# A change to a kernel

A Trainium2 kernel in raw Bass. Each change is traced through the code before it is run; then its result is given, and at the end why.

## The inputs

The reference program's inputs, by name, type and shape:

~~~text
x: float32 [16, 224, 512]
ctx_1024: float32 [16, 750, 512]
L0_attn_wq: float32 [512, 512]
L0_attn_aq: float32 [16, 512]
L0_attn_bq: float32 [512, 16]
L0_attn_wk: float32 [512, 512]
L0_attn_ak: float32 [16, 512]
L0_attn_bk: float32 [512, 16]
L0_attn_wv: float32 [512, 512]
L0_attn_av: float32 [16, 512]
L0_attn_bv: float32 [512, 16]
L0_attn_wo: float32 [512, 512]
L0_attn_ao: float32 [16, 512]
L0_attn_bo: float32 [512, 16]
L0_xattn_sa_wq: float32 [512, 512]
L0_xattn_sa_bq: float32 [512]
L0_xattn_sa_wk: float32 [512, 512]
L0_xattn_sa_bk: float32 [512]
L0_xattn_sa_wv: float32 [512, 512]
L0_xattn_sa_bv: float32 [512]
L0_xattn_ln1_g: float32 [512]
L0_xattn_ln1_b: float32 [512]
L0_xattn_ca_wq: float32 [512, 512]
L0_xattn_ca_bq: float32 [512]
L0_xattn_ca_wk: float32 [512, 512]
L0_xattn_ca_bk: float32 [512]
L0_xattn_ca_wv: float32 [512, 512]
L0_xattn_ca_bv: float32 [512]
L0_xattn_ln2_g: float32 [512]
L0_xattn_ln2_b: float32 [512]
L0_xattn_fc1_w: float32 [512, 2048]
L0_xattn_fc1_b: float32 [2048]
L0_xattn_fc2_w: float32 [2048, 512]
L0_xattn_fc2_b: float32 [512]
L0_xattn_ln3_g: float32 [512]
L0_xattn_ln3_b: float32 [512]
L0_ffn_w1: float32 [2048, 512]
L0_ffn_b1: float32 [2048]
L0_ffn_w2: float32 [512, 2048]
L0_ffn_b2: float32 [512]
~~~

## The kernel

This version passes the check below. Parts that the changes do not touch are left out, as marked.

~~~python
from contextlib import ExitStack
import math
import concourse.bass as bass
from concourse import mybir
ALU = mybir.AluOpType
ACT = mybir.ActivationFunctionType
AX = mybir.AxisListType
F32 = mybir.dt.float32
F16 = mybir.dt.float16
BF16 = mybir.dt.bfloat16
P = 128
D = 512
DC = D // P
T = 224
HD = 32
GH = P // HD
G = D // P
TILES = (0, T - P)
S_X, S_WEIGHT = 4.0, 16.0
S_STACK = S_X * S_WEIGHT
S_ACT = 16.0
# ... lines 22 to 24 left out
S_QK = S_STACK * S_STACK
ROOT = math.sqrt(HD)
EXP_SCALE = 1.0 / (S_QK * ROOT)
# ... lines 28 to 31 left out
VW = 2 * HD + 1
ST_RING = 3
FF = 2048
# ... lines 35 to 49 stand in the diff
                 "S2 k0a splitc0 E1 S3 k0b norm S4 V0 q k1a M0 k1b V1 M1 spill S5 apply x0 x1 stack V2 V3 V4 M2 "
                 "S6 S7 V5 row v0a M3 S8 E0 v0b M4 S9 V6 V7 V8 S10 M5 S11 v1 M6 loadc0 S0 V9 V10 V11 M7 S1",
                 "E1 q M0 S2 S3 V0 c0 splitc1 k0a M1 S4 c1 k0b k1a M2 S5 V1 k1b row V2 S6 V3 M3 V4 S7 S8 v0a V5 M4 E0 "
                 "S9 v0b V6 M5 S10 spill S11 V7 v1 V8 M6 S0 V9 stack loadc1 V10 S1 V11 M7",
                 "E1 S2 S3 q V0 c2 V1 row V2 splitc2 c3 M0 S4 k1a M1 loadc2 S5 k1b M2 S6 S7 V3 V4 V5 k0a E0 M3 S8 k0b "
# ... lines 55 to 81 left out
def wait(eng, sem, value):
    if not isinstance(value, int) or value > 0:
        eng.wait_ge(sem, value)
def wait_apart(eng, sem, value, passed):
    wait(eng, sem, value)
# ... lines 87 to 137 left out
class Preparation:
    def __init__(self, sem, small, pieces, memory, sums):
        self.pieces, self.sums_at = pieces, sums
        self.loaded, self.stored = [sem("loaded0"), sem("loaded1")], [sem("stored0"), sem("stored1")]
        self.scaled, self.done, self.summed = sem("scaled"), sem("done"), sem("summed")
        self.sums_stored, self.sums_in, self.mean_step = sem("sums_stored"), sem("sums_in"), sem("mean_step")
        self.rows = memory[:, 0:2048].rearrange("p (s n) -> p s n", s=2)
# ... lines 145 to 147 left out
        self.loads, self.stores = {0: [], 1: []}, {0: [], 1: []}
# ... lines 149 to 199 left out
    def vector(self, dve, m):
# ... lines 201 to 203 left out
        if self.pieces[k][0] == "sum":
            column = self.pieces[k][2]
            dve.wait_ge(self.loaded[k % 2], self.loads[k % 2][k // 2] + 16)
# ... lines 207 to 217 left out
    def gpsimd(self, pool, m):
        k = m - 1
        if not 0 <= k < len(self.pieces) or self.pieces[k][0] in ("sum", "mean"):
            return
        place = k % 2
        rows, steps = self.rows[:, place, :], 2 * (self.worked(k)[1] - 1)
        pool.wait_ge(self.loaded[place], self.loads[place][k // 2] + 16)
        wait(pool, self.stored[place], self.stores[place][k // 2])
        if self.pieces[k][0] == "split":
            pool.tensor_scalar(rows, rows, self.pieces[k][4], 1.0, ALU.mult, ALU.mult).then_inc(self.scaled, 1)
            pool.wait_ge(self.scaled, steps + 1)
            pool.tensor_scalar(self.hi[:, place, :], rows, 1.0, 1.0, ALU.mult, ALU.mult).then_inc(self.scaled, 1)
            pool.wait_ge(self.scaled, steps + 2)
            pool.tensor_tensor(self.lo[:, place, :], rows, self.hi[:, place, :], ALU.subtract).then_inc(self.done, 1)
        else:
            which = self.pieces[k][2]
            pool.wait_ge(self.mean_step, 3)
            pool.tensor_scalar(rows, rows, self.inverse[:, which:which + 1], MAGIC, ALU.mult, ALU.add
                               ).then_inc(self.scaled, 1)
            pool.wait_ge(self.scaled, steps + 1)
            pool.tensor_scalar(rows, rows, -MAGIC, 1.0, ALU.add, ALU.mult).then_inc(self.scaled, 1)
            pool.wait_ge(self.scaled, steps + 2)
            pool.tensor_scalar(self.hi[:, place, :], rows, 1.0, -1.0, ALU.min, ALU.max
                               ).then_inc(self.done, 1)
class Memory:
    def __init__(self, nc, st):
        def sb(name, shape, dt=F32):
            return st.enter_context(nc.sbuf_tensor(f"at_{name}", shape, dt))
        self.sb = sb
# ... lines 247 to 257 left out
        self.x_parts = early[0:T // 2, 3072:4096].bitcast(F16).rearrange("p (t i d) -> p t i d", i=2, t=2)
        self.c_parts = prep[:, 0:3072].bitcast(F16).rearrange("p (c i d) -> p c i d", i=2, d=D)
# ... lines 260 to 270 left out
        def stack(flat, keys):
# ... lines 272 to 276 left out
        self.cross_stacks = [stack(flat, 6 * KC_CROSS) for flat in (
            first[:, 6144:8092].bitcast(F16), second[:, 3008:4956].bitcast(F16),
            stacks[:, 3896:7792], stacks[:, 0:3896])]
        self.cross_values = [value(flat, KC_CROSS, 6) for flat in (
# ... lines 281 to 286 stand in the diff
        self.o_sum = sb("o_sum", [P, 2, GH, HD])
        self.rden = sb("rden", [P, 2, 2, GH])
        self.o = self.o_flat[:, :].rearrange("p (b t d) -> p b t d", b=2, t=2)
        self.yn_flat = sb("yn", [P, 2 * D])
        self.z, self.yn, self.y = sb("z", [P, 2, D]), self.yn_flat[:, :].rearrange("p (t d) -> p t d", t=2), sb("y", [P, 2, D])
# ... lines 292 to 297 left out
        self.v_bias, self.gain, self.shift = sb("v_bias", [P, D]), sb("gain", [P, D]), sb("shift", [P, D])
# ... lines 299 to 322 left out
        layer, last = self.jobs[self.number[job] - 2]
        return layer.released(*last)
class Signals:
    def __init__(self, sem):
        self.x_rows_in = [sem("x_rows_in0"), sem("x_rows_in1")]
# ... lines 328 to 330 left out
        self.stacked = [sem("stacked0"), sem("stacked1")]
        self.mrow_in = [sem("mrow_in0"), sem("mrow_in1")]
# ... lines 333 to 338 stand in the diff
        self.ve_done, self.rstd_done = sem("ve_done"), sem("rstd_done")
        self.yn_done, self.stored = sem("yn_done"), sem("stored")
# ... lines 341 to 343 left out
        self.c_rows_in = [sem(f"c_rows_in{n}") for n in range(3)]
        self.x_hi_done, self.x_split, self.c_hi_done, self.c_split = (
            sem("x_hi_done"), sem("x_split"), sem("c_hi_done"), sem("c_split"))
        self.slots_set, self.rows_clear = sem("slots_set"), sem("rows_clear")
        self.xt_in, self.ct_in = [sem("xt_in0"), sem("xt_in1")], [sem("ct_in0"), sem("ct_in1")]
        self.b_cols_in, self.b_cols_done = sem("b_cols_in"), sem("b_cols_done")
class Attention:
    STACK_DMAS = 4
    def __init__(self, nc, signals, index, tag, mem, jobs, x_in, kv_in, x_out, w, biases, norm, before):
        self.index, self.tag, self.mem, self.jobs, self.before = index, tag, mem, jobs, before
        self.x_in, self.kv_in, self.x_out, self.w, self.biases, self.norm = x_in, kv_in, x_out, w, biases, norm
        self.NB = x_in.shape[0]
        self.b0, self.b_end = index * self.NB, (index + 1) * self.NB
        self.cross, self.causal = kv_in is not None, before is None
# ... lines 358 to 360 left out
        self.KC = self.KT // self.NCH
        self.QTILES = (2 if self.cross else 1) * GH
        self.PAIRS = self.NCH // 2 * GH
# ... lines 364 to 367 left out
        self.tile0, self.pair0 = (0, 0) if before is None else (before.tile_end, before.pair_end)
        self.tile_end = self.tile0 + G * self.NB * self.QTILES
        self.pair_end = self.pair0 + G * self.NB * self.PAIRS
        sb = mem.sb
        self.mx, self.mrow = mem.mx[1 if self.cross else 0], mem.mrow
        self.stats, self.mv, self.ve, self.rstd = mem.stats, mem.mv, mem.ve, mem.rstd
        self.spill = nc.dram_tensor(f"{tag}_spill", [2, P, 2 * T + 2 * self.KT], F16).ap()
        s = signals
        if biases is not None:
            self.b_cols, self.b_cols_done = sb(f"{tag}_b_cols", [P, 2, G]), s.b_cols_done
        self.x_rows_in, self.x_res_in, self.spilled, self.stacked, self.mrow_in = (
            s.x_rows_in, s.x_res_in, s.spilled, s.stacked, s.mrow_in)
# ... lines 380 to 385 stand in the diff
        self.w_in, self.z_done, self.res_done = s.w_in, s.z_done, s.res_done
        self.yg_done, self.y_done, self.v_bias_in, self.gain_in = s.yg_done, s.y_done, s.v_bias_in, s.gain_in
        self.c_rows_in, self.slots_set, self.rows_clear = s.c_rows_in, s.slots_set, s.rows_clear
        self.xt_in, self.ct_in = s.xt_in, s.ct_in
        self.x_hi_done, self.x_split, self.c_hi_done, self.c_split = s.x_hi_done, s.x_split, s.c_hi_done, s.c_split
# ... lines 391 to 405 left out
        if kind in self.ALL_JOBS and n != "first half":
            self.jobs.add(self, (kind, b, g), not self.by_scalar(kind), kind not in self.UNSPLIT_JOBS)
    def halves_of(self, kind, b, g):
        if kind in self.HALVED:
# ... lines 410 to 415 left out
        for kind in self.UNIT_JOBS:
# ... lines 417 to 426 left out
    def pair(self, b, g, n):
        return self.pair0 + (G * (b - self.b0) + g) * self.PAIRS + n
# ... lines 429 to 435 left out
        return self.stacks[self.place(b, g)][:, :, T:]
    def vs(self, b, g):
# ... lines 438 to 443 stand in the diff
        if self.by_scalar(kind):
            return self.proj_hi, self.hi_index[kind, b, g] + 1
        return self.proj_free, self.free_index[kind, b, g] + 1
    def inputs_in(self, b, kind):
        if not self.cross:
            return [self.released("x1", b, 0)]
        turn = (b - self.b0) // 2 + 1
# ... lines 451 to 463 left out
    def destination(self, kind, b, g, part):
        mem, KC, NCH, KT = self.mem, self.KC, self.NCH, self.KT
        if kind in ("x0", "x1"):
            k = int(kind[1])
            return mem.xt[:, b % 2, part, 2 * k:2 * k + 2, :], P, 2 * T, dict(c=2)
        if kind in ("ot0", "ot1"):
# ... lines 470 to 494 left out
        return S_X if kind[0] in "xo" else 1.0
    def parts_of(self, kind, b, g, bank):
        hi, lo, ps = self.destination(kind, b, g, 0)[0], self.destination(kind, b, g, 1)[0], self.source(kind, b, g, bank)
        if self.biases is None or kind[0] not in "qk":
# ... lines 499 to 505 left out
    def sync(self, sp, kind, b, g, n):
        mem, before = self.mem, self.before
        if kind == "load":
            if before is not None:
                sp.wait_ge(self.stored, 32 * (b - self.NB + 1))
            if b >= 2 and self.back(b, 2).cross:
                sp.wait_ge(self.x_split, b - 1 - self.b0)
            elif b >= 2:
                sp.wait_ge(self.proj_full, self.full_index["x1", b - 2, 0] + 1)
            for t, q0 in enumerate(TILES):
                rows, q0 = (T // 2, t * T // 2) if self.cross else (P, q0)
                sp.dma_start(mem.x_rows[0:rows, b % 2, t, :], self.x_in[b - self.b0, q0:q0 + rows, :]
                             ).then_inc(self.x_rows_in[b % 2], 16)
        elif kind == "load c":
            if b == self.b0:
                sp.wait_ge(self.rows_clear, 1)
            wait(sp, self.c_split, 3 * (b - self.b0 - 1) + n + 1 if b > self.b0 else 0)
            rows = self.kv_in[b - self.b0]
            if n < 2:
                two = rows[2 * n * P:(2 * n + 2) * P, :].rearrange("(c p) d -> p c d", p=P)
# ... lines 526 to 530 left out
        elif self.cross and kind in ("x0", "x1"):
# ... lines 532 to 538 left out
        elif self.cross and kind in self.IN_JOBS:
# ... lines 540 to 594 left out
        for rows, chunks, at in tiles:
# ... lines 596 to 607 left out
    def project(self, pe, kind, b, g, bank, n, halves):
        mem, w, KC, KT = self.mem, self.w_part, self.KC, self.KT
# ... lines 610 to 627 left out
        for w0, rows, t0, nt, at in wanted:
# ... lines 629 to 633 left out
    def tensor(self, pe, kind, b, g, n):
        mem, QTILES, HALF = self.mem, self.QTILES, self.HALF
        KC, KT, NCH = self.KC, self.KT, self.NCH
        if kind in self.ALL_JOBS:
# ... lines 638 to 643 left out
            if kind in ("x0", "x1"):
                if kind == "x0":
                    pe.wait_ge(self.x_rows_in[b % 2], 32 * (b // 2 + 1))
# ... lines 647 to 649 left out
            elif kind in ("ot0", "ot1"):
                pe.wait_ge(self.o_done, self.no(b, G - 1, 1, 1))
# ... lines 652 to 677 left out
        elif kind == "max":
# ... lines 679 to 681 left out
            if self.cross or n == 0 and g == 0 and b == self.b0:
                wait(pe, self.max_done, self.tile(b, g, n))
# ... lines 684 to 688 left out
            else:
                wait(pe, self.max_done, self.tile(b, g, n) - 1)
# ... lines 691 to 703 left out
        elif kind == "scores":
            qs, ks = self.qs(b, g), self.ks(b, g)
            if n == 0:
# ... lines 707 to 714 stand in the diff
                first = self.causal and c > 0
                q0, at = (c * KC if self.causal else 0), (c - c0) * T
                if first:
                    pe.matmul(mem.ps_st[0:KC, bank, at:at + T], mem.mask_eye[0:KC, 0:KC], mem.mask_k[:, c, :],
# ... lines 719 to 721 left out
                if self.causal and not first:
                    last = pe.matmul(mem.ps_st[0:KC, bank, at:at + KC], mem.mask_eye[0:KC, 0:KC],
                                     mem.mask_k[:, c, 0:KC], start=False, stop=True)
            last.then_inc(self.st_full, 1)
        elif kind == "values":
            vs = self.vs(b, g)
            if n % HALF == 0:
# ... lines 729 to 735 stand in the diff
                    at = (c - c0) * T + q0
                    both = [(mem.p_hi[0:KC, n % 4, at:at + P], VW), (mem.p_lo[0:KC, n % 4, at:at + P], HD + 1)]
                    for k, (left, cols) in enumerate(both if c == 0 else both[::-1]):
# ... lines 739 to 743 left out
    def scalar(self, act, kind, b, g, n):
        mem, HALF = self.mem, self.HALF
        if n == "first half":
            return
        if kind in self.ALL_JOBS and self.by_scalar(kind):
            act.wait_ge(self.proj_full, self.full_index[kind, b, g] + 1)
            wait(act, self.mrow_in[g % 2], 16 * ((G * b + g) // 2))
            act.activation(self.mrow[:, g % 2, :], mem.ps_proj[0:GH, self.jobs.bank(kind, b, g), 0:T], ACT.Copy, bias=LIFT,
                           scale=-1.0 / S_QK).then_inc(self.proj_hi, 1)
        elif kind in self.ALL_JOBS and kind not in self.UNSPLIT_JOBS:
            if kind[0] in "qk" and kind == self.first_stacked(b, g):
                wait(act, self.spilled[g % 2], 16 * ((G * b + g) // 2))
# ... lines 756 to 764 left out
        elif kind == "scores":
            m = self.pair(b, g, n)
            act.wait_ge(self.st_full, m + 1)
# ... lines 768 to 774 stand in the diff
                wait(act, self.osum_done, self.no(b, g, 1, -1))
                wait(act, self.rden_done, self.no(b, g, 1, -1))
            act.copy(mem.o_raw[:, g % 2, :, 2 * VW * n:2 * VW * (n + 1)], mem.ps_pv).then_inc(self.pv_evac, 1)
    def vector(self, dve, kind, b, g, n):
        mem, before = self.mem, self.before
        if n == "first half":
            return
        if kind in self.ALL_JOBS and not self.by_scalar(kind):
            bank = self.jobs.bank(kind, b, g)
            if kind[0] == "y":
                t = int(kind[1])
                dve.wait_ge(self.proj_full, self.full_index[kind, b, g] + 1)
                if t == 0:
                    wait(dve, self.yn_done, 2 * b)
                    dve.wait_ge(self.x_res_in[b % 2], 32 * (b // 2 + 1))
                dve.scalar_tensor_tensor(mem.z[:, t, :], mem.ps_proj[:, bank, :], 1.0 / S_STACK, mem.x_res[:, b % 2, t, :],
                                         ALU.mult, ALU.add).then_inc(self.proj_free, 1)
            elif kind == "row":
                dve.wait_ge(self.proj_full, self.full_index[kind, b, g] + 1)
                wait(dve, self.mrow_in[g % 2], 16 * ((G * b + g) // 2))
                dve.tensor_scalar(self.mrow[:, g % 2, :], mem.ps_proj[0:GH, bank, 0:T], -1.0 / S_QK, LIFT,
                                  ALU.mult, ALU.add).then_inc(self.proj_free, 1)
# ... lines 797 to 804 left out
        elif kind == "max":
# ... lines 806 to 809 left out
                dve.tensor_reduce(self.mx[:, at, t, h:h + 1], mem.ps_qk[:, :, 0:self.KT // 2], AX.XY, ALU.max
                                  ).then_inc(self.max_done, 1)
# ... lines 812 to 818 stand in the diff
        elif kind == "evacuate" and n == 1:
            dve.wait_ge(self.pv_evac, self.no(b, g, 2, 2))
            wait(dve, self.o_done, self.no(b, g, 1, -1))
            dve.reciprocal(mem.rden[:, g % 2, :, :].unsqueeze(3), self.o_view(g, HD, HD + 1)).then_inc(self.rden_done, 1)
        elif kind == "norm":
# ... lines 824 to 829 left out
            wait(dve, self.yn_done, 2 * b)
# ... lines 831 to 833 left out
        elif kind == "set slot":
            if g >= 2:
                dve.wait_ge(self.pv_done, before.pair_end)
# ... lines 837 to 844 left out
        elif kind == "apply":
            dve.wait_ge(self.rstd_done, b + 1)
            if self.norm is None:
                wait(dve, self.stored, 32 * b)
            else:
                wait(dve, self.y_done, b - self.NB)
            for t in range(2):
                dve.tensor_scalar((mem.y if self.norm is None else mem.yn)[:, t, :], mem.z[:, t, :], self.mv[:, t, 0:1],
                                  self.rstd[:, t:t + 1], ALU.subtract, ALU.mult).then_inc(self.yn_done, 1)
# ... lines 854 to 881 stand in the diff
            wait(pool, self.o_done, u)
            pool.tensor_tensor(mem.o_sum[:, :, :, :], self.o_view(g, 0, HD), self.o_view(g, HD + 1, VW), ALU.add
# ... lines 884 to 892 left out
            pool.tensor_tensor(out, mem.o_sum[:, :, :, :],
                               mem.rden[:, g % 2, :, :].unsqueeze(3).to_broadcast([P, 2, GH, HD]),
                               ALU.mult).then_inc(self.o_done, 1)
# ... lines 896 to 902 left out
            if g == G - 1 and not self.has_wo:
                pool.wait_ge(self.o_done, u + 1)
                pool.wait_ge(self.res_done, b - self.NB + 1)
                wait(pool, self.yn_done, 2 * b)
# ... lines 907 to 912 left out
            pool.tensor_tensor(self.rstd[:, :], self.ve[:, :], mem.neghalf[:, :], ALU.pow).then_inc(self.rstd_done, 1)
        elif kind == "apply" and self.norm is not None:
# ... lines 915 to 923 stand in the diff
class FeedForward:
    ROWS = 2 * P
    FC, FB = FF // P, FF // 512
    def __init__(self, sem, mem, jobs, cross, x_in, x_skip, x_out, fc1, fc2, bit1, bit2, bit_biases, norm, b1_cols, b2_in,
                 w_mean):
        self.mem, self.jobs, self.cross = mem, jobs, cross
# ... lines 930 to 932 left out
        self.last = self.NB - 1
        self.fc1, self.fc2, self.bit1, self.bit2, self.bit_biases, self.norm = fc1, fc2, bit1, bit2, bit_biases, norm
# ... lines 935 to 941 left out
        self.x_rows_in = [sem("x_rows_in0"), sem("x_rows_in1")]
        self.skip_in, self.skip_done, self.stored = sem("skip_in"), sem("skip_done"), sem("stored")
# ... lines 944 to 955 left out
        self.counts, self.at, self.g_index = dict.fromkeys(self.STEPS, 0), {}, {}
    def views(self, mem):
# ... lines 958 to 965 left out
        self.full = mem.masks[:, 1024:2048].rearrange("p (i n) -> p i n", i=2)
# ... lines 967 to 981 left out
        at = 0
        def carve(*shape):
            nonlocal at
            n = math.prod(shape)
            part = small[:, at:at + n]
# ... lines 987 to 995 left out
    def step(self, b):
        def of(kind, at, tiles=(0, 1), n=0):
            return self, kind, at, tiles, n
        now, late, later, soon = 0 <= b < self.NB, 0 <= b - 1 < self.NB, 0 <= b - 2 < self.NB, b + 1 < self.NB
# ... lines 1000 to 1053 left out
        yield from (of(kind, 0) for kind in ("norm5", "apply5", "x5", "x_scale", "x_round", "xq in"))
# ... lines 1055 to 1071 left out
        if kind in self.F_JOBS:
            if n == 0:
                self.jobs.take_bank(self, (kind, b, 0))
        elif kind in self.G_JOBS:
# ... lines 1076 to 1094 left out
    def sync(self, sp, kind, b, tiles, n):
        cross = self.cross
# ... lines 1097 to 1121 left out
        elif kind == "load":
            if b < 2:
                sp.wait_ge(cross.x_split, cross.NB)
            else:
                sp.wait_ge(self.z_done, 2 * (b - 1))
            sp.wait_ge(cross.stored, 32 * (cross.b0 + (self.ROWS * (b + 1) - 1) // T + 1))
            for t in range(2):
                sp.dma_start(self.x_rows[:, b % 2, t, :], self.x_in[b, t * P:(t + 1) * P, :]).then_inc(self.x_rows_in[b % 2], 16)
# ... lines 1130 to 1142 left out
        elif kind == "hq in":
            for t in tiles:
                sp.wait_ge(self.h_dve, self.done("h_dve", "h_round", b, t))
                wait(sp, self.d_full, 2 * (b - 1) + t + 1 if b > 0 else 0)
                sp.dma_start(self.hqt[:, :, t * P:(t + 1) * P], self.hq[t], transpose=True).then_inc(self.hqt_in[t], 16)
        elif kind == "apply6":
            for t in tiles:
                sp.wait_ge(self.y_dve, self.done("y_dve", kind, b, t))
                sp.dma_start(self.x_out[b, t * P:(t + 1) * P, :], self.y[:, t, :]).then_inc(self.stored, 16)
    def tensor(self, pe, kind, b, tiles, n):
        mem, ROWS, FB, FC = self.mem, self.ROWS, self.FB, self.FC
        if kind in self.F_JOBS:
# ... lines 1155 to 1158 left out
            if j < 2:
                if j == 0:
                    pe.wait_ge(self.x_rows_in[b % 2], 32 * (b // 2 + 1))
# ... lines 1162 to 1179 left out
        elif kind in self.C0_PARTS or kind == "c1":
            t, chunks = tiles[0], range(FC)
            if t == 0:
                part, size = self.C0_PARTS.index(kind), FC // len(self.C0_PARTS)
                chunks = chunks[part * size:(part + 1) * size]
            if t == 0:
                pe.wait_ge(self.f_lo, self.f_number(f"f{chunks[0] // 2}", b) + 1)
# ... lines 1187 to 1195 left out
                                     start=c == 0 and k == 0, stop=c == FC - 1 and k == 2)
            if chunks[-1] == FC - 1:
                last.then_inc(self.c_full, 1)
        elif kind in self.G_JOBS:
            index, bank = self.g_index[kind, b, tiles[0]], self.g_bank(kind, b, tiles[0])
            if index == 0:
                pe.wait_ge(self.cross.lo_done, self.cross.pair_end)
            wait(pe, self.g_free, index - 1)
            t, f = tiles[0], int(kind[1]) % FB
            if b == 0 and kind == "g0":
                pe.wait_ge(self.w1_in, 16)
            pe.wait_ge(self.xqt_in[t], 16 * (b + 1))
            for c in range(DC):
# ... lines 1209 to 1211 left out
        elif kind in ("d0", "d1"):
            t = tiles[0]
            if b == 0 and t == 0:
                pe.wait_ge(self.w2_in, 16 * len(self.w2_pieces))
                pe.wait_ge(self.cross.pv_evac, self.cross.no(self.cross.b_end, 0, 2, 0))
            pe.wait_ge(self.hqt_in[t], 16 * (b + 1))
            wait(pe, self.z2_done, 2 * b + t - 1)
# ... lines 1219 to 1222 left out
    def scalar(self, act, kind, b, tiles, n):
        mem, ROWS, FB = self.mem, self.ROWS, self.FB
        if kind[0] == "f" and kind[1] != "x" and n < 3:
            return
        if kind in self.F_JOBS:
# ... lines 1228 to 1230 left out
            wait(act, self.f_lo, number - 1)
            if j < 2:
                act.activation(self.full[:, j % 2, :], src, ACT.Copy, scale=S_ACT)
                act.activation(self.xt[:, 0, 2 * j:2 * j + 2, :], src.rearrange("p (c t) -> p c t", c=2), ACT.Copy,
                               scale=S_ACT).then_inc(self.f_free, 1)
# ... lines 1236 to 1242 left out
        elif kind == "x5":
            act.wait_ge(self.x_dve, self.done("x_dve", "apply5", b, tiles[0]))
            for t in tiles:
                wait(act, self.xqt_in[t], 16 * b)
# ... lines 1247 to 1249 left out
        elif kind[0:4] == "gelu":
# ... lines 1251 to 1255 left out
            wait(act, self.hqt_in[t], 16 * b if k % FB == 0 else 0)
# ... lines 1257 to 1273 left out
    def scales(self, dve, which, chain, first, pool_chain, pool_count, columns, tiles):
        at = slice(tiles[0], tiles[-1] + 1)
# ... lines 1276 to 1278 left out
        dve.tensor_scalar(ms, ms, 1.0 / (D if which == 0 else FF), EPS, ALU.mult, ALU.add).then_inc(chain, 1)
# ... lines 1280 to 1286 left out
        mem, FB, z = self.mem, self.FB, self.z
        if kind[0] == "f" and kind[1] != "x" and n < 3:
            return
        if kind in self.F_JOBS:
# ... lines 1291 to 1335 left out
        elif kind in self.G_JOBS:
# ... lines 1337 to 1377 left out
        at = slice(tiles[0], tiles[-1] + 1)
# ... lines 1379 to 1382 left out
    def gpsimd(self, pool, kind, b, tiles, n):
        mem, at, t0 = self.mem, slice(tiles[0], tiles[-1] + 1) if tiles else None, tiles[0] if tiles else None
        def rows_of(vector):
            return vector[:, :].unsqueeze(1).to_broadcast([P, len(tiles), D])
        if kind == "skip add":
            pool.wait_ge(self.skip_in, 32 * (b + 1))
            if b == 0:
                pool.wait_ge(self.vectors_in, 64)
            pool.tensor_tensor(self.skip_rows, self.skip_rows, rows_of(mem.shift), ALU.add).then_inc(self.skip_done, 1)
        elif kind == "x bias":
            pool.wait_ge(self.x_rows_in[b % 2], 32 * (b // 2 + 1))
            pool.wait_ge(self.f_full, self.f_number("fx1", b) + 1)
            if b == 0:
                pool.wait_ge(self.b2_in, 16)
            pool.tensor_tensor(self.x_rows[:, b % 2], self.x_rows[:, b % 2], rows_of(mem.b2_row), ALU.add
                               ).then_inc(self.x_biased, 1)
        elif kind == "norm3":
            pool.wait_ge(self.x_dve, self.done("x_dve", kind, b, t0))
            self.root(pool, 0, self.x_pool, self.begun("x_pool", kind, b, t0, 0), tiles)
        elif kind == "apply3":
            pool.wait_ge(self.x_dve, self.done("x_dve", kind, b, t0))
            self.link(pool, pool.tensor_tensor(self.z[:, at, :], self.z[:, at, :], rows_of(mem.gain), ALU.mult), self.x_pool,
                      self.begun("x_pool", kind, b, t0, 1))
            pool.wait_ge(self.skip_done, b + 1)
            pool.tensor_tensor(self.z[:, at, :], self.z[:, at, :], self.skip_rows[:, at, :], ALU.add).then_inc(self.x_pool, 1)
        elif kind == "norm5":
            pool.wait_ge(self.x_dve, self.done("x_dve", kind, b, t0))
            self.root(pool, 1, self.x_pool, self.begun("x_pool", kind, b, t0, 0), tiles)
        elif kind == "x_scale":
            pool.wait_ge(self.x_dve, self.begun("x_dve", kind, b, t0, 2))
            pool.tensor_tensor(self.rms[:, 0, at], self.ms[:, 0, at], mem.neghalf[:, 0:len(tiles)], ALU.pow
                               ).then_inc(self.x_pool, 1)
        elif kind == "h_scale":
            pool.wait_ge(self.h_dve, self.begun("h_dve", kind, b, t0, 3))
            pool.tensor_tensor(self.rms[:, 1, at], self.ms[:, 1, at], mem.neghalf[:, 0:len(tiles)], ALU.pow
                               ).then_inc(self.h_pool, 1)
        elif kind == "bias2":
            pool.wait_ge(self.z2_done, 2 * b + tiles[-1] + 1)
            pool.tensor_tensor(self.z2[:, at, :], self.z2[:, at, :], rows_of(self.bb2), ALU.add).then_inc(self.y_pool, 1)
        elif kind == "last":
            pool.wait_ge(self.y_dve, self.done("y_dve", kind, b, t0))
            self.root(pool, 2, self.y_pool, self.begun("y_pool", kind, b, t0, 0), tiles)
def pipeline(nc, sems, x, ctx, x1, x2, x3, out, attn, loras, sa_parts, sa_bias, ln1, ca_parts, ca_bias, ln2, f1_parts, fc1_b,
             f2_parts, fc2_b, ln3, w1, bit1_b, w2, bit2_b, prep, sums):
    st = ExitStack()
    def sem(name):
        return sems.enter_context(nc.semaphore(f"at_{name}"))
    with st:
        mem, jobs, signals = Memory(nc, st), Jobs(), Signals(sem)
        causal = Attention(nc, signals, 0, "causal", mem, jobs, x, None, x1, attn, None, None, None)
        own = Attention(nc, signals, 1, "self", mem, jobs, x1, None, x2, sa_parts, sa_bias, ln1, causal)
        cross = Attention(nc, signals, 2, "cross", mem, jobs, x2, ctx, x3, ca_parts, ca_bias, ln2, own)
        layers, NB = [causal, own, cross], x.shape[0]
        pieces = []
        for n, d in enumerate(attn):
            rows = d.rearrange("(c p) n -> p c n", p=P)
            for c in (0, 2):
                pieces.append((rows[:, c:c + 2, :], *(part[:, c:c + 2, 512 * n:512 * (n + 1)] for part in causal.w_part)))
        weights = causal.first_weights = WeightSplit(sem, pieces, loras, mem.stage, mem.ab, mem.ps_lora)
        preparation = Preparation(sem, lambda name, shape: mem.sb(name, shape)[:, :], prep, mem.prep, sums)
# ... lines 1443 to 1447 left out
        PREP_GROUPS = ((0, 1, 2), (0, 3))
        def resolve(b, g=0):
            b, g = b + g // G, g % G
            return (layers[b // NB], b, g) if 0 <= b < NB * len(layers) else None
        def step(layer, b, g):
            turn = None
            if layer.index < 2 and g in PREP_GROUPS[layer.index]:
                turns = PREP_GROUPS[layer.index]
                turn = layer.index * NB * len(PREP_GROUPS[0]) + (b - layer.b0) * len(turns) + turns.index(g)
# ... lines 1457 to 1462 stand in the diff
                if token[:-1] in table.HALVED:
                    token, part = token[:-1], "first half" if token[-1] == "a" else 0
                if kind == "S":
                    at, what = resolve(b, g + (0 if n >= layer.AHEAD else 1)), ("scores", n)
                elif kind == "V":
                    at, what = (layer, b, g), ("values", n)
                elif kind == "M":
                    at, what = resolve(b, g + layer.MAX_AHEAD), ("max", n)
                elif kind == "E":
                    at, what = resolve(b, g - n), ("evacuate", n)
                elif token == "row":
                    at, what = resolve(b, g + layer.ROW_AHEAD), ("row", 0)
                elif token in layer.UNIT_JOBS or token in ("spill", "stack"):
                    at, what = resolve(b, g + layer.JOBS_AHEAD), (token, part)
                elif token in layer.IN_JOBS:
# ... lines 1478 to 1486 stand in the diff
                elif token == "residual":
                    at, what = (layer, b, 0), (token, 0)
                else:
                    at, what = resolve(b - (2 if token == "store" and table is causal else 1)), (token, 0)
# ... lines 1491 to 1494 left out
                if token == "stack" and turn is not None and turn < len(prep) + 2:
                    yield at[0], "stack", at[1], at[2], 0
                    yield None, "prep", 0, 0, turn
                    continue
                if kind in ("E", "S", "M") or token in ("row", "spill", "stack") or token in at[0].UNIT_JOBS:
# ... lines 1500 to 1505 stand in the diff
            yield from loads(0)
            yield None, "weights", 0, 0, 0
# ... lines 1508 to 1519 stand in the diff
                yield causal, "scores", 0, 0, n
        def spread(work, among):
            for n, event in enumerate(among):
                yield from work[n * len(work) // len(among):(n + 1) * len(work) // len(among)]
# ... lines 1524 to 1532 stand in the diff
                    steps.append([(cross, kind, b0 + at, 0, n) for kind, at, n in loads.get((b, g), [])]
                                 + list(step(own, b0 + b, g)))
            for events in steps[:7]:
                yield from events
# ... lines 1537 to 1539 left out
            rest = [e for events in steps[7:] for e in events] + [(own, "evacuate", b0 - 1, G - 1, 1)]
            early = cross.inputs(0) + list(cross.unit(0)) + list(cross.unit(1))
            yield from spread(early, rest)
            for g in (2, 3):
# ... lines 1544 to 1552 stand in the diff
            work = list(cross.unit(2)) + cross.inputs(1)
            yield from spread(work, [m for u in range(cross.MAX_AHEAD) for m in cross.maxima(u)])
            yield cross, "row", b0, 0, 0
            for n in range(cross.AHEAD):
                yield cross, "scores", b0, 0, n
        def turnover():
# ... lines 1559 to 1568 left out
            rows = [n for n, event in enumerate(steps[1]) if event[1] == "row"][0]
# ... lines 1570 to 1573 left out
            yield cross, "evacuate", last, G - 1, 1
            yield of("w in", 0)
            yield of("skip", 0, 0, 1)
            yield from parts[0:3]
# ... lines 1578 to 1583 stand in the diff
            yield from parts[5:]
            yield from rest[2 * ffn.FB:]
        events = list(start())
        for b in range(NB):
            for g in range(G):
# ... lines 1589 to 1599 left out
        last = cross.b_end - 1
# ... lines 1601 to 1610 left out
        for layer, kind, b, g, n in events:
# ... lines 1612 to 1615 left out
        def _(sp):
            for layer, kind, b, g, n in events:
# ... lines 1618 to 1633 left out
                elif kind == "third weights":
                    preparation.stored_through(sp, 11)
                    sp.wait_ge(causal.proj_free, causal.free_index["y1", NB - 1, 0] + 1)
                    cross.sync(sp, "weights in", cross.b0, 0, 0)
            preparation.sync_end(sp)
            sp.wait_ge(signals.stored, 32 * NB * len(layers))
            sp.wait_ge(ffn.stored, 32 * ffn.NB)
# ... lines 1641 to 1702 left out
def decoder_layer(nc, x, ctx, attn, loras, sa, sa_bias, ln1, ca, ca_bias, ln2, fc1, fc1_b, fc2, fc2_b, ln3,
                  bit1, bit1_b, bit2, bit2_b, out):
    x1, x2, x3 = (nc.dram_tensor(n, list(x.shape), F32).ap() for n in ("x1", "x2", "x3"))
    def scratch(name, shape, dt=F16):
        return nc.dram_tensor(name, shape, dt).ap()
# ... lines 1708 to 1714 left out
    split, add, round_ = [], [], []
# ... lines 1716 to 1738 left out
def kernel(**inputs):
# ... lines 1740 to 1744 left out
    def give(name, a):
        a = np.ascontiguousarray(a)
        arrays[name] = a
        return nc.dram_tensor(name, a.shape, mybir.dt.from_np(a.dtype), kind="ExternalInput").ap()
    def row(prefix, *names):
# ... lines 1750 to 1769 left out
~~~

## The check

Each version is built for the chip and then run in the instruction-level simulator with its race detector on. The run must end, and the outputs must be finite and agree with the reference within bounds. A version can fail by a data race, a semaphore race, a deadlock, NaN or inf, wrong values, a read of memory that it has not written, or a refusal by the build. The simulator fills memory that was never written with NaN and refuses most reads of bytes that still belong to an earlier tile.

## Change 1, to the kernel above

~~~diff
--- before.py
+++ after.py
@@ -35,15 +35,15 @@
 KC_CROSS = 125
 KT_PAD = 752
 ORDERS = {
-    "causal": (("S1 E1 M0 M1 row S2 qka qkb S3 spill V0 residual stack M2 V1 v0a M3 E0 V2 v0b load S0 V3",
+    "causal": (("S1 E1 M0 M1 row S2 qka qkb S3 spill V0 residual stack M2 V1 v0a M3 E0 V2 v0b S0 V3",
                  "E1 S1 row M0 S2 store qka M1 qkb v0a S3 V0 v0b V1 E0 M2 spill ot0 stack S0 V2 ot1 M3 V3",
                  "E1 S1 S2 x0 M0 V0 qka S3 V1 qkb M1 spill S0 E0 y0a y0b x1 M2 M3 V2 v0a v0b stack y1a y1b row V3",
-                 "M0 norm E1 S1 qka M1 S2 qkb V0 V1 M2 row E0 S3 M3 S0 v0a v0b V2 spill apply V3 stack"),
+                 "M0 norm load E1 S1 qka M1 S2 qkb V0 V1 M2 row E0 S3 M3 S0 v0a v0b V2 spill apply V3 stack"),
                (5, 3, 2, 1)),
-    "self": (("M0 S1 residual load S2 E1 qka M1 S3 qkb V0 spill V1 E0 M2 M3 row S0 V2 V3 v0a v0b stack",
+    "self": (("M0 S1 residual S2 E1 qka M1 S3 qkb V0 spill V1 E0 M2 M3 row S0 V2 V3 v0a v0b stack",
                  "M0 norm row M1 S1 S2 S3 qka E1 qkb v0a V0 M2 spill M3 V1 E0 v0b V2 V3 stack apply S0",
                  "x0 S1 S2 M0 E1 qka qkb V0 S3 V1 M1 E0 v0a v0b spill x1 stack V2 V3 M2 M3 S0 row",
-                 "S1 store qka E1 M0 S2 M1 V0 qkb spill V1 M2 E0 S3 v0a v0b M3 S0 V2 row V3 stack"),
+                 "S1 store load qka E1 M0 S2 M1 V0 qkb spill V1 M2 E0 S3 v0a v0b M3 S0 V2 row V3 stack"),
                (5, 3, 2, 1)),
     "cross": (("c4 E1 S2 k0a V0 V1 M0 k0b V2 M1 S3 q row M2 S4 V3 k1a M3 residual c5 S5 k1b M4 S6 V4 S7 S8 V5 v0a M5 "
                  "E0 S9 v0b V6 S10 spill V7 load M6 splitx S11 S0 V8 v1 S1 stack V9 M7 V10 V11",
@@ -281,6 +281,7 @@
             second[:, 4956:5736].bitcast(F16), prep[:, 3072:3852].bitcast(F16),
             values[:, 1560:3120], values[:, 0:1560])]
         self.p_flat, self.o_raw_flat, self.o_flat = sb("p", [P, 1792]), sb("o_raw", [P, 2048]), sb("o", [P, 2048])
+        self.p_full = sb("p_full", [P, 2 * T])
         self.p_hi, self.p_lo = (self.p_flat[:, n * 896:(n + 1) * 896].bitcast(F16).rearrange("p (r t) -> p r t", r=4)
                                 for n in range(2))
         self.o_raw = self.o_raw_flat[:, 0:1040].rearrange("p (g t v) -> p g t v", g=2, t=2)
@@ -333,6 +334,7 @@
         self.qk_full, self.max_done = sem("qk_full"), sem("max_done")
         self.st_full, self.exp_done, self.lo_done, self.pv_done = (
             sem("st_full"), sem("exp_done"), sem("lo_done"), sem("pv_done"))
+        self.pool_lo_done = sem("pool_lo_done")
         self.pv_evac, self.rden_done, self.osum_done, self.o_done = (
             sem("pv_evac"), sem("rden_done"), sem("osum_done"), sem("o_done"))
         self.stats_done, self.mv_done = sem("stats_done"), sem("mv_done")
@@ -380,6 +382,7 @@
         self.proj_full, self.proj_hi, self.proj_free = s.proj_full, s.proj_hi, s.proj_free
         self.qk_full, self.max_done = s.qk_full, s.max_done
         self.st_full, self.exp_done, self.lo_done, self.pv_done = s.st_full, s.exp_done, s.lo_done, s.pv_done
+        self.pool_lo_done = s.pool_lo_done
         self.pv_evac, self.rden_done, self.osum_done, self.o_done = s.pv_evac, s.rden_done, s.osum_done, s.o_done
         self.stats_done, self.mv_done, self.ve_done, self.rstd_done = s.stats_done, s.mv_done, s.ve_done, s.rstd_done
         self.yn_done, self.stored = s.yn_done, s.stored
@@ -438,6 +441,21 @@
         return self.values[self.place(b, g)]
     def st_bank(self, b, g, n):
         return self.pair(b, g, n) % ST_RING
+    def lo_by_pool(self, n):
+        return self.cross and n % 4 == 3
+    def lo_ready(self, b, g, n):
+        pair = self.pair(b, g, n)
+        turn, at = divmod(pair - self.pair0, 4)
+        if self.lo_by_pool(n):
+            return self.pool_lo_done, turn + 1
+        return self.lo_done, self.pair0 + 3 * turn + at + 1 if self.cross else pair + 1
+    def st_bank_released(self, b, g, n):
+        pair = self.pair(b, g, n) - ST_RING
+        if pair < self.pair0 or not self.cross:
+            return self.lo_done, pair + 1
+        b_, n_ = divmod(pair - self.pair0, G * self.PAIRS)
+        g_, n_ = divmod(n_, self.PAIRS)
+        return (self.exp_done, pair + 1) if self.lo_by_pool(n_) else self.lo_ready(self.b0 + b_, g_, n_)
     def by_scalar(self, kind):
         return self.cross and kind == "row"
     def released(self, kind, b, g):
@@ -707,8 +725,7 @@
                 pe.wait_ge(self.mrow_in[g % 2], 16 * ((G * b + g) // 2 + 1))
                 if self.cross and b == self.b0:
                     pe.wait_ge(self.slots_set, 2 * g + 2)
-            m = self.pair(b, g, n)
-            wait(pe, self.lo_done, m - ST_RING + 1)
+            wait(pe, *self.st_bank_released(b, g, n))
             bank = self.st_bank(b, g, n)
             h, c0 = n // (NCH // 2), 2 * (n % (NCH // 2))
             for c in (c0, c0 + 1):
@@ -729,7 +746,7 @@
                 wait(pe, self.pv_evac, self.no(b, g, 2, n // HALF))
             if n == 0:
                 pe.wait_ge(self.proj_free, self.free_index[self.LAST_V, b, g] + 1)
-            pe.wait_ge(self.lo_done, self.pair(b, g, n + 1))
+            pe.wait_ge(*self.lo_ready(b, g, n))
             h, c0 = n // (NCH // 2), 2 * (n % (NCH // 2))
             for c in (c0, c0 + 1):
                 for t, q0 in enumerate(TILES):
@@ -768,7 +785,8 @@
             wait(act, self.pv_done, m - 3)
             scores = mem.ps_st[0:self.KC, self.st_bank(b, g, n), 0:2 * T]
             act.activation(mem.p_hi[0:self.KC, n % 4, :], scores, ACT.Exp, scale=EXP_SCALE)
-            act.activation(scores, scores, ACT.Exp, scale=EXP_SCALE).then_inc(self.exp_done, 1)
+            full = mem.p_full[0:self.KC, :] if self.lo_by_pool(n) else scores
+            act.activation(full, scores, ACT.Exp, scale=EXP_SCALE).then_inc(self.exp_done, 1)
         elif kind == "evacuate":
             act.wait_ge(self.pv_done, self.pair(b, g, HALF * (n + 1)))
             if n == 0:
@@ -812,7 +830,7 @@
             else:
                 dve.tensor_reduce(self.mx[:, at, :, n], mem.ps_qk[:, n % 2, 0:2 * T].rearrange("p (t k) -> p t k", t=2),
                                   AX.X, ALU.max).then_inc(self.max_done, 1)
-        elif kind == "scores":
+        elif kind == "scores" and not self.lo_by_pool(n):
             dve.wait_ge(self.exp_done, self.pair(b, g, n + 1))
             dve.tensor_tensor(mem.p_lo[0:self.KC, n % 4, :], mem.ps_st[0:self.KC, self.st_bank(b, g, n), 0:2 * T],
                               mem.p_hi[0:self.KC, n % 4, :], ALU.subtract).then_inc(self.lo_done, 1)
@@ -854,28 +872,40 @@
     def gpsimd(self, pool, kind, b, g, n):
         mem, at = self.mem, b - self.b0
         if kind == "split x":
-            pool.wait_ge(self.x_rows_in[b % 2], 32 * (b // 2 + 1))
-            if at >= 1:
-                pool.wait_ge(self.xt_in[(b - 1) % 2], 32 * ((at - 1) // 2 + 1))
             rows = mem.x_rows[0:T // 2, b % 2, :, :]
-            pool.tensor_scalar(rows, rows, S_X, 1.0, ALU.mult, ALU.mult).then_inc(self.x_hi_done, 1)
-            pool.wait_ge(self.x_hi_done, 2 * at + 1)
-            pool.tensor_scalar(mem.x_parts[:, :, 0, :], rows, 1.0, 1.0, ALU.mult, ALU.mult).then_inc(self.x_hi_done, 1)
-            pool.wait_ge(self.x_hi_done, 2 * at + 2)
-            pool.tensor_tensor(mem.x_parts[:, :, 1, :], rows, mem.x_parts[:, :, 0, :], ALU.subtract
-                               ).then_inc(self.x_split, 1)
+            if n == 0:
+                pool.wait_ge(self.x_rows_in[b % 2], 32 * (b // 2 + 1))
+                pool.tensor_scalar(rows, rows, S_X, 1.0, ALU.mult, ALU.mult).then_inc(self.x_hi_done, 1)
+            elif n == 1:
+                if at >= 1:
+                    pool.wait_ge(self.xt_in[(b - 1) % 2], 32 * ((at - 1) // 2 + 1))
+                pool.wait_ge(self.x_hi_done, 2 * at + 1)
+                pool.tensor_scalar(mem.x_parts[:, :, 0, :], rows, 1.0, 1.0, ALU.mult, ALU.mult).then_inc(self.x_hi_done, 1)
+            else:
+                pool.wait_ge(self.x_hi_done, 2 * at + 2)
+                pool.tensor_tensor(mem.x_parts[:, :, 1, :], rows, mem.x_parts[:, :, 0, :], ALU.subtract
+                                   ).then_inc(self.x_split, 1)
         elif kind == "split c":
-            chunks = slice(2 * n, 2 * n + 2)
-            pool.wait_ge(self.c_rows_in[n], (16 if n < 2 else 32) * (at + 1))
-            if at >= 1:
-                pool.wait_ge(self.ct_in[(b - 1) % 2], 96 * ((at - 1) // 2 + 1))
+            two, n = divmod(n, 3)
+            chunks = slice(2 * two, 2 * two + 2)
             rows = mem.c_rows[:, chunks, :]
-            pool.tensor_scalar(rows, rows, S_X, 1.0, ALU.mult, ALU.mult).then_inc(self.c_hi_done, 1)
-            pool.wait_ge(self.c_hi_done, 6 * at + 2 * n + 1)
-            pool.tensor_scalar(mem.c_parts[:, chunks, 0, :], rows, 1.0, 1.0, ALU.mult, ALU.mult).then_inc(self.c_hi_done, 1)
-            pool.wait_ge(self.c_hi_done, 6 * at + 2 * n + 2)
-            pool.tensor_tensor(mem.c_parts[:, chunks, 1, :], rows, mem.c_parts[:, chunks, 0, :], ALU.subtract
-                               ).then_inc(self.c_split, 1)
+            if n == 0:
+                pool.wait_ge(self.c_rows_in[two], (16 if two < 2 else 32) * (at + 1))
+                pool.tensor_scalar(rows, rows, S_X, 1.0, ALU.mult, ALU.mult).then_inc(self.c_hi_done, 1)
+            elif n == 1:
+                if at >= 1:
+                    pool.wait_ge(self.ct_in[(b - 1) % 2], 96 * ((at - 1) // 2 + 1))
+                pool.wait_ge(self.c_hi_done, 6 * at + 2 * two + 1)
+                pool.tensor_scalar(mem.c_parts[:, chunks, 0, :], rows, 1.0, 1.0, ALU.mult, ALU.mult
+                                   ).then_inc(self.c_hi_done, 1)
+            else:
+                pool.wait_ge(self.c_hi_done, 6 * at + 2 * two + 2)
+                pool.tensor_tensor(mem.c_parts[:, chunks, 1, :], rows, mem.c_parts[:, chunks, 0, :], ALU.subtract
+                                   ).then_inc(self.c_split, 1)
+        elif kind == "scores" and self.lo_by_pool(n):
+            pool.wait_ge(self.exp_done, self.pair(b, g, n + 1))
+            pool.tensor_tensor(mem.p_lo[0:self.KC, n % 4, :], mem.p_full[0:self.KC, :], mem.p_hi[0:self.KC, n % 4, :],
+                               ALU.subtract).then_inc(self.pool_lo_done, 1)
         elif kind == "evacuate" and n == 1:
             u = G * b + g
             pool.wait_ge(self.pv_evac, self.no(b, g, 2, 2))
@@ -915,9 +945,12 @@
             pool.wait_ge(self.yn_done, 2 * b + 2)
             if at == 0:
                 pool.wait_ge(self.gain_in, 32 * self.index)
-            wait(pool, self.stored, 32 * b)
             pool.tensor_tensor(mem.yn[:, :, :], mem.yn[:, :, :], mem.gain[:, :].unsqueeze(1).to_broadcast([P, 2, D]),
                                ALU.mult).then_inc(self.yg_done, 1)
+            if not self.cross:
+                self.gpsimd(pool, "shift", b, g, n)
+        elif kind == "shift":
+            wait(pool, self.stored, 32 * b)
             pool.wait_ge(self.yg_done, b - self.NB + 1)
             pool.tensor_tensor(mem.y[:, :, :], mem.yn[:, :, :], mem.shift[:, :].unsqueeze(1).to_broadcast([P, 2, D]),
                                ALU.add).then_inc(self.y_done, 1)
@@ -1457,6 +1490,7 @@
             table = causal if layer is own and b == own.b0 else layer
             if layer is own and b == own.b0 + 1 and g == 1:
                 yield causal, "store", b - 2, 0, 0
+            later = []
             for token in table.order[g]:
                 kind, n = token.rstrip("0123456789"), token[len(token.rstrip("0123456789")):]
                 part, n = 0, int(n or 0)
@@ -1478,9 +1512,9 @@
                     late = layer.cross and g == 0
                     at, what = None if late and b == layer.b0 else resolve(b + (1 if late else 2)), (token, part)
                 elif kind in ("splitx", "splitc"):
-                    at, what = resolve(b + 2), (kind[:-1] + " " + kind[-1], n)
+                    at, what = resolve(b + 2), (kind[:-1] + " " + kind[-1], 3 * n)
                 elif kind in ("load", "loadc"):
-                    at = resolve(b + (3 if layer.cross else 2))
+                    at = resolve(b + (3 if layer.cross else 4))
                     what = ("load" if kind == "load" else "load c", n)
                 elif token in causal.OUT_JOBS:
                     at, what = resolve(b - 1), (token, part)
@@ -1500,6 +1534,13 @@
                     yield at[0], what[0], at[1], at[2], what[1]
                 else:
                     yield at[0], what[0], at[1], 0 if kind != "V" else g, what[1]
+                if kind in ("splitx", "splitc"):
+                    later += [(at[0], what[0], at[1], 0, what[1] + part) for part in (1, 2)]
+                elif token == "apply" and at[0].cross:
+                    later.append((at[0], "shift", at[1], 0, 0))
+                elif kind == "S" and later:
+                    yield later.pop(0)
+            yield from later
         def start():
             def loads(b):
                 yield causal, "load", b, 0, 0
@@ -1508,12 +1549,14 @@
             yield from causal.inputs(0)
             yield from loads(1)
             yield from causal.unit(0)
+            yield from loads(2)
             yield from causal.unit(1)
             work = causal.inputs(1)
             for u in range(2, causal.JOBS_AHEAD):
                 work += list(causal.unit(u))
             maxima = [m for u in range(causal.MAX_AHEAD) for m in causal.maxima(u)]
             yield from spread(work, maxima)
+            yield from loads(3)
             for g in range(causal.ROW_AHEAD):
                 yield causal, "row", 0, g, 0
             for n in range(causal.AHEAD):
@@ -1524,9 +1567,10 @@
                 yield event
         def change():
             b0 = cross.b0
-            loads = {(-3, 0): [("load", 0, 0), ("load c", 0, 0)], (-3, 1): [("load c", 0, 1), ("split x", 0, 0)],
-                     (-3, 2): [("load c", 0, 2), ("split c", 0, 0)], (-3, 3): [("split c", 0, 1), ("load c", 1, 0)],
-                     (-2, 0): [("split c", 0, 2), ("load c", 1, 1), ("load", 1, 0)], (-2, 1): [("load c", 1, 2)]}
+            loads = {(-3, 0): [("load", 0, 0), ("load c", 0, 0)], (-3, 1): [("load c", 0, 1), ("split x", 0, 0), ("split x", 0, 1), ("split x", 0, 2)],
+                     (-3, 2): [("load c", 0, 2)] + [("split c", 0, part) for part in (0, 1, 2)],
+                     (-3, 3): [("split c", 0, part) for part in (3, 4, 5)] + [("load c", 1, 0)],
+                     (-2, 0): [("split c", 0, part) for part in (6, 7, 8)] + [("load c", 1, 1), ("load", 1, 0)], (-2, 1): [("load c", 1, 2)]}
             steps = []
             for b in range(-3, 0):
                 for g in range(G):
@@ -1544,9 +1588,10 @@
                 for n in range(2):
                     yield cross, "set slot", b0, g, n
             yield cross, "v bias in", b0, 0, 0
-            yield cross, "split x", b0 + 1, 0, 0
-            for n in range(3):
-                yield cross, "split c", b0 + 1, 0, n
+            for part in range(3):
+                yield cross, "split x", b0 + 1, 0, part
+            for part in range(9):
+                yield cross, "split c", b0 + 1, 0, part
             yield cross, "load", b0 + 2, 0, 0
             for n in range(3):
                 yield cross, "load c", b0 + 2, 0, n
@@ -1578,6 +1623,7 @@
             yield cross, "norm", last, 0, 0
             yield from parts[3:5]
             yield cross, "apply", last, 0, 0
+            yield cross, "shift", last, 0, 0
             yield cross, "store", last, 0, 0
             yield of("vectors in", 0)
             yield of("skip add", 0, 0, 1)
~~~

### Trace

**Step 1. The diff, hunk by hunk.**
- ORDERS: in "causal" and "self" the token `load` moves from group 0 to group 3. It touches the SP queue and `x_rows`.
- Memory: adds `p_full`, [P, 448] fp32 in SBUF, one slot.
- Signals and Attention: add the semaphore `pool_lo_done`.
- Helpers: `lo_by_pool`, `lo_ready` and `st_bank_released` give new counts for `lo_done`, `pool_lo_done` and `exp_done`.
- `tensor`: the "scores" and "values" waits use these helpers; they touch `ps_st` and `p_lo`.
- `scalar`: the second Exp writes `p_full` for some n, in place of `ps_st`.
- `vector`: skips "scores" for those n, so one `lo_done` increment goes with it.
- `gpsimd`: "split x" and "split c" are cut into parts, a "scores" branch is added, and "shift" is cut out of "apply".
- - `step`, `start`, `change`, `turnover`: spread the parts, move loads earlier, and add a final "shift".

**Step 2. Legality of the Pool subtraction.** `pool.tensor_tensor(mem.p_lo[...], mem.p_full[...], mem.p_hi[...], ALU.subtract)`: all three operands are in SBUF. The Trainium skill's PSUM page says GpSimd cannot access PSUM, and moving the fp32 exponentials into `p_full` respects that. ACT writes `p_full[0:KC, :]`, 125 rows of 448 columns, and Pool reads the same rows and columns under the same name. The shape matches `ps_st[..., 0:2 * T]`. Pool waits `exp_done >= pair + 1`, an increment attached to the second Exp. No unwritten read.

**Step 3. Is the single `p_full` slot overwritten while Pool reads it?** The cross orders list S0 to S11, so PAIRS = 12 and pool pairs are n = 3, 7, 11. Take n = 7, m = pair0 + 7. ACT executes `wait(act, self.pv_done, m - 3)`, so values of pairs through m - 4 = pair0 + 3 are done. PE's values for that pair wait on `lo_ready(b, g, 3)` = (`pool_lo_done`, 0 + 1). Pool's read of the n = 3 slot therefore ended before ACT writes n = 7. At a unit boundary, n = 3 of the next unit is pair0 + 15; values of pair0 + 11 must be finished, with turn 2 and `pool_lo_done >= 3`. The chain through `pv_done` orders every reuse.

**Step 4. Counts in `lo_ready`.** For cross, DVE increments on pairs 0, 1, 2, 4, 5, 6, and so on. Pair 5 has turn 1, at 1: `pair0 + 3 + 1 + 1` = pair0 + 5, and the DVE increments are 0, 1, 2, 4, 5, five of them. Pair 10 has turn 2, at 2: pair0 + 9, and nine increments exist by then. A value wait for n = 4 asks pair0 + 4, which is correct. The producers and these waits agree.

**Step 5. Ring of three score banks.** The pair at pair0 + 6 reuses the bank of pair0 + 3. `st_bank_released` finds n_ = 3 and returns (`exp_done`, pair0 + 4). ACT's second Exp for n = 3 only reads `ps_st` and is the bank's last user, as DVE skips it. The pair at pair0 + 7 follows pair0 + 4: (`lo_done`, pair0 + 4), again exact. For pair0, pair0 + 1 and pair0 + 2 the function takes the first return, the earlier layer's `lo_done` of pair + 1, where each pair still increments. All ring waits are satisfiable.

**Step 6. Who else counts `lo_done`?** The helpers change the total. Before, each pair of every layer added one, so the final value was `pair_end`. Now the vector branch reads `elif kind == "scores" and not self.lo_by_pool(n)`, and for cross three of every twelve pairs add nothing. With N = G * NB * 12 cross pairs, the final value is pair0 + 9 * G * NB, while `pair_end = self.pair0 + G * NB * 12`.

FeedForward.tensor, which no hunk edits, holds:
`if index == 0:`
`    pe.wait_ge(self.cross.lo_done, self.cross.pair_end)`

For G = 4 and even NB = 1 the semaphore would stop at pair0 + 36 against a wait for pair0 + 48. The gap is 12 * NB and grows with NB. `self.cross` is the cross Attention, whose `lo_done` is the shared signal `s.lo_done`.

**Step 7. Could anything fill the gap?** The Pool branch ends in `.then_inc(self.pool_lo_done, 1)`, another semaphore. A hidden extra increment of `lo_done` before the last cross pair's wait would have put the exact counts of the old `pe.wait_ge(self.lo_done, self.pair(b, g, n + 1))` ahead of the data, so none fits the passing code there; one after the last pair is unlikely, as no printed line makes it. Cross is the last attention layer. The first G job has index 0 and is reached, since the final output needs g0. PE stops there, and `g0` never issues. Later PE work, including `d0` and `d1`, stands behind it on the in-order stream, and SP's `sp.wait_ge(ffn.stored, 32 * ffn.NB)` is never met. That wait has no way out.

**Step 8. Split parts.** "split c" now decodes `divmod(n, 3)`. For parts 3, 4, 5, `two` = 1 and the waits are 6 * at + 3 and 6 * at + 4; earlier parts give 6 * at + 2. Pool runs parts in event order, and change() lists 0 to 8. The `ct_in` wait moves to part 1, before the first write of `c_parts`; part 0 only scales `c_rows`, which the DMA filled. "split x" follows the same pattern with its own semaphore.

**Step 9. "shift".** The `stored` wait now stands before the write of `mem.y`, the buffer the store reads. The `yg_done` wait before reading `yn` remains. For non-cross layers "apply" calls "shift" directly; the turnover adds it for the last batch. Nothing is lost.

**Step 10. Earlier loads.** In `start`, `loads(2)` makes SP wait on x1 of batch 0, from `causal.inputs(0)` issued before; `loads(3)` waits on x1 of batch 1, inside `work`. Steady state issues load b + 4 in group 3, after `x1` of b + 2 in group 2. Near the end of self, `resolve(b + 4)` can name a cross batch that change() also loads; the filter, if any, is in the left-out lines 1491 to 1494, so this stays open.

**Step 11. Weighing.** The ring, `p_full` and split parts close. The wait in the first G job is certain on every schedule: PE asks `lo_done` for `pair_end`, and a quarter of cross pairs now count elsewhere. The open point in step 10 is only possible. The forecast is a deadlock at the entry to the feed-forward's g0.

Verdict before the run: it deadlocks (chance of passing: 3 in 100).

### Result

The version deadlocked.

~~~text
DeadlockException: Deadlock detected!
simulate(): machine quiescent with 33 timeline(s) still parked — deadlock:
  core 0 I-3121: parked on SemWait { wait: SyncWait { sync_type: semaphore, id: 207, ant_name: Some("at_ffn_h_dve"), wait_mode: sem_ge_imm, wait_value: Some(17), wait_reg: None }, receive_overhead_ns: 0 }
  core 0 I-40850: parked on SemWait { wait: SyncWait { sync_type: semaphore, id: 117, ant_name: Some("at_lo_done"), wait_mode: sem_ge_imm, wait_value: Some(1280), wait_reg: None }, receive_overhead_ns: 12 }
  core 0 I-54133: parked on SemWait { wait: SyncWait { sync_type: semaphore, id: 193, ant_name: Some("at_ffn_g_free"), wait_mode: sem_ge_imm, wait_value: Some(1), wait_reg: None }, receive_overhead_ns: 8 }
  core 0 I-62752: parked on SemWait { wait: SyncWait { sync_type: semaphore, id: 192, ant_name: Some("at_ffn_g_full"), wait_mode: sem_ge_imm, wait_value: Some(1), wait_reg: None }, receive_overhead_ns: 7 }
[cut]
~~~

## Trying a fix

Steps 6 and 7 found it: I-40850's `at_lo_done` wait for 1280 is `self.cross.pair_end`; the total is now 1088. The list is cut. The repair can require DVE's true final count and `exp_done` for the Pool pairs' bank reads.

~~~diff
--- before.py
+++ after.py
@@ -1233,5 +1233,7 @@
             index, bank = self.g_index[kind, b, tiles[0]], self.g_bank(kind, b, tiles[0])
             if index == 0:
-                pe.wait_ge(self.cross.lo_done, self.cross.pair_end)
+                cross = self.cross
+                pe.wait_ge(*cross.lo_ready(cross.b_end - 1, G - 1, cross.PAIRS - 2))
+                pe.wait_ge(cross.exp_done, cross.pair_end)
             wait(pe, self.g_free, index - 1)
             t, f = tiles[0], int(kind[1]) % FB
~~~

For the last n = 10, `lo_ready` gives 512 + 3 * 191 + 2 + 1 = 1088, DVE's final count. `exp_done` counts every pair, so 1280 is reachable and covers ACT's read of the last score bank. Both producers increment in order and precede `g0` as before. The risk is a second fault that the stop hid: a feed-forward reuse resting on a left-out `lo_done` wait, or the moved loads of step 10. The former deadlock should be gone. Chance of passing: 80 in 100.

The patched version passed the check.

The run confirms that 1088 on `lo_done` and 1280 on `exp_done` are both reached and that the stop hid no further failure under this check; the patched version was not run on a chip. The patch cures the fault: it waits for the last readers of the score banks, Vector's n = 10 and ACT's n = 11. That the G jobs write those banks is inferred from the wait that the patch replaces; `g_bank` is left out. It gives up no part of the change. The moved loads and split parts were not tested alone.

## Why change 1 failed

The rule that decides the case, that a wait above the number of increments never ends, comes from the code and the message; the Trainium skill's page on debugging hangs lists unsatisfiable semaphore waits as a cause. Before the change Vector was the last reader of every score bank and counted every pair, so `pair_end` was both reachable and sufficient. A chip would hang too (not run).

The trace in hindsight. The forecast was right. Step 6 decided it, comparing the quarter of cross pairs moved away with the unedited `pair_end` wait, and step 7 found no other increment.

Step 10 rested on left-out lines and stayed open. The patched version keeps those loads unchanged and passed, so the doubt held no failure under this check.

To carry over. When some increments of a shared semaphore are moved to another one, search for every wait on the old one, in other classes too, recompute the count that it asks for, and see that the moved work is still covered where the wait relied on it. Here the waits inside `Attention` were corrected, but the next stage's `pair_end` wait was not.
